# Dependency tracking between the two PSUM banks of a shared pair in the fast layer, through watched engine handles

A Trainium2 kernel in Tile, reviewed for correctness before it was run.

## The reference

~~~python
import numpy as np
import jax
import jax.numpy as jnp
def _softmax(x, axis=-1):
    return jax.nn.softmax(x, axis=axis)
def _gelu(x):
    return jax.nn.gelu(x, approximate=True)
def _silu(x):
    return jax.nn.silu(x)
def _sigmoid(x):
    return jax.nn.sigmoid(x)
def _layernorm(x, axis=-1, eps=1e-05):
    m = jnp.mean(x, axis=axis, keepdims=True)
    v = jnp.var(x, axis=axis, keepdims=True)
    return (x - m) / jnp.sqrt(v + eps)
def _scatter_add(tgt, idx, src, axis=0):
    return tgt.at[idx].add(src)
def _segment_sum(src, seg, n):
    return jax.ops.segment_sum(src, seg, n)
kernel_name = 'mk_seq_preln_d1_jaxref_r4_86b858'
def setup_inputs(seed: int=0):
    np.random.seed(seed)
    _w = jnp.asarray
    def _L0_attn_setup():
        import math
        import jax, jax.numpy as jnp
        import numpy as np
        N_EMBD = 256
        N_HEAD = 16
        HEAD_DIM = N_EMBD // N_HEAD
        def alibi_slopes(n_heads):
            start = 2.0 ** (-2.0 ** (-(math.log2(n_heads) - 3)))
            return np.array([start * start ** i for i in range(n_heads)], dtype=np.float32)
        key = jax.random.key(seed)
        k1, k2, k3 = jax.random.split(key, 3)
        B, T, C = (2, 512, N_EMBD)
        x = jax.random.normal(k1, (B, T, C), dtype=jnp.float32)
        w_attn = jax.random.normal(k2, (3 * C, C), dtype=jnp.float32) * (1.0 / math.sqrt(C))
        w_proj = jax.random.normal(k3, (C, C), dtype=jnp.float32) * (1.0 / math.sqrt(C))
        return {'x': x, 'w_attn': w_attn, 'w_proj': w_proj}
    _L0_attn_in = _L0_attn_setup()
    def _L0_ffn_setup():
        import jax, jax.numpy as jnp
        import numpy as np
        H = 16
        E = 8
        EPS = 1e-05
        def _layernorm(x, g, b):
            mu = jnp.mean(x, axis=-1, keepdims=True)
            var = jnp.mean(jnp.square(x - mu), axis=-1, keepdims=True)
            return (x - mu) * jax.lax.rsqrt(var + EPS) * g + b
        key = jax.random.key(seed)
        T, B, C = (256, 8, 256)
        ks = jax.random.split(key, 12)
        s = 0.02
        return {'x': jax.random.normal(ks[0], (T, B, C), jnp.float32), 'in_proj_w': jax.random.normal(ks[1], (3 * C, C), jnp.float32) * s, 'in_proj_b': jnp.zeros((3 * C,), jnp.float32), 'out_w': jax.random.normal(ks[2], (C, C), jnp.float32) * s, 'out_b': jnp.zeros((C,), jnp.float32), 'ln1_g': jnp.ones((C,), jnp.float32), 'ln1_b': jnp.zeros((C,), jnp.float32), 'router_w': jax.random.normal(ks[3], (E, C), jnp.float32) * s, 'router_b': jnp.zeros((E,), jnp.float32), 'w1': jax.random.normal(ks[4], (E, C, C), jnp.float32) * s, 'b1': jnp.zeros((E, C), jnp.float32), 'w2': jax.random.normal(ks[5], (E, C, C), jnp.float32) * s, 'b2': jnp.zeros((E, C), jnp.float32), 'ln2_g': jnp.ones((C,), jnp.float32), 'ln2_b': jnp.zeros((C,), jnp.float32)}
    _L0_ffn_in = _L0_ffn_setup()
    _d = {'L0_attn_x': _L0_attn_in['x'], 'L0_attn_w_attn': _L0_attn_in['w_attn'], 'L0_attn_w_proj': _L0_attn_in['w_proj'], 'L0_ffn_in_proj_w': _L0_ffn_in['in_proj_w'], 'L0_ffn_in_proj_b': _L0_ffn_in['in_proj_b'], 'L0_ffn_out_w': _L0_ffn_in['out_w'], 'L0_ffn_out_b': _L0_ffn_in['out_b'], 'L0_ffn_ln1_g': _L0_ffn_in['ln1_g'], 'L0_ffn_ln1_b': _L0_ffn_in['ln1_b'], 'L0_ffn_router_w': _L0_ffn_in['router_w'], 'L0_ffn_router_b': _L0_ffn_in['router_b'], 'L0_ffn_w1': _L0_ffn_in['w1'], 'L0_ffn_b1': _L0_ffn_in['b1'], 'L0_ffn_w2': _L0_ffn_in['w2'], 'L0_ffn_b2': _L0_ffn_in['b2'], 'L0_ffn_ln2_g': _L0_ffn_in['ln2_g'], 'L0_ffn_ln2_b': _L0_ffn_in['ln2_b']}
    _x0 = _d['L0_attn_x']
    _d['L0_attn_x'] = jax.random.normal(jax.random.fold_in(jax.random.key(seed), 1), (4, 1024, 256), dtype=_x0.dtype)
    del _x0
    return _d
def reference(L0_attn_x, L0_attn_w_attn, L0_attn_w_proj, L0_ffn_in_proj_w, L0_ffn_in_proj_b, L0_ffn_out_w, L0_ffn_out_b, L0_ffn_ln1_g, L0_ffn_ln1_b, L0_ffn_router_w, L0_ffn_router_b, L0_ffn_w1, L0_ffn_b1, L0_ffn_w2, L0_ffn_b2, L0_ffn_ln2_g, L0_ffn_ln2_b):
    def _L0_attn_ref(x, w_attn, w_proj):
        import math
        import jax, jax.numpy as jnp
        import numpy as np
        N_EMBD = 256
        N_HEAD = 16
        HEAD_DIM = N_EMBD // N_HEAD
        def alibi_slopes(n_heads):
            start = 2.0 ** (-2.0 ** (-(math.log2(n_heads) - 3)))
            return np.array([start * start ** i for i in range(n_heads)], dtype=np.float32)
        B, T, C = x.shape
        H, D = (N_HEAD, HEAD_DIM)
        qkv = x @ w_attn.T
        q, k, v = jnp.split(qkv, 3, axis=-1)
        q = q.reshape(B, T, H, D).transpose(0, 2, 1, 3)
        k = k.reshape(B, T, H, D).transpose(0, 2, 1, 3)
        v = v.reshape(B, T, H, D).transpose(0, 2, 1, 3)
        att = jnp.einsum('bhqd,bhkd->bhqk', q, k) * (1.0 / math.sqrt(D))
        pos = jnp.arange(T)
        rel = pos[None, :] - pos[:, None]
        slopes = jnp.asarray(alibi_slopes(H))[:, None, None]
        causal = rel <= 0
        bias = jnp.where(causal, slopes * rel, -jnp.inf)
        att = att + bias[None]
        att = jax.nn.softmax(att, axis=-1)
        y = jnp.einsum('bhqk,bhkd->bhqd', att, v)
        y = y.transpose(0, 2, 1, 3).reshape(B, T, C)
        return y @ w_proj.T
    def _L0_ffn_ref(x, in_proj_w, in_proj_b, out_w, out_b, ln1_g, ln1_b, router_w, router_b, w1, b1, w2, b2, ln2_g, ln2_b):
        import jax, jax.numpy as jnp
        import numpy as np
        H = 16
        E = 8
        EPS = 1e-05
        def _layernorm(x, g, b):
            mu = jnp.mean(x, axis=-1, keepdims=True)
            var = jnp.mean(jnp.square(x - mu), axis=-1, keepdims=True)
            return (x - mu) * jax.lax.rsqrt(var + EPS) * g + b
        T, B, C = x.shape
        D = C // H
        qkv = x @ in_proj_w.T + in_proj_b
        q, k, v = jnp.split(qkv, 3, axis=-1)
        q = q.reshape(T, B, H, D)
        k = k.reshape(T, B, H, D)
        v = v.reshape(T, B, H, D)
        scale = 1.0 / np.sqrt(D).astype(np.float32)
        scores = jnp.einsum('tbhd,sbhd->bhts', q, k) * scale
        attn = jax.nn.softmax(scores, axis=-1)
        ctx = jnp.einsum('bhts,sbhd->tbhd', attn, v).reshape(T, B, C)
        attn_out = ctx @ out_w.T + out_b
        h = _layernorm(x + attn_out, ln1_g, ln1_b)
        flat = h.reshape(-1, C)
        logits = flat @ router_w.T + router_b
        probs = jax.nn.softmax(logits, axis=-1)
        _, top_i = jax.lax.top_k(probs, 2)
        assign = jnp.max(top_i, axis=-1)
        out = jnp.zeros_like(flat)
        for e in range(E):
            he = jax.nn.gelu(flat @ w1[e].T + b1[e], approximate=False)
            oe = he @ w2[e].T + b2[e]
            out = jnp.where((assign == e)[:, None], oe, out)
        moe_out = out.reshape(T, B, C)
        return _layernorm(h + moe_out, ln2_g, ln2_b)
    x = L0_attn_x
    x = x + _L0_attn_ref(_layernorm(x, axis=-1), L0_attn_w_attn, L0_attn_w_proj)
    x = x + _L0_ffn_ref(_layernorm(x, axis=-1), L0_ffn_in_proj_w, L0_ffn_in_proj_b, L0_ffn_out_w, L0_ffn_out_b, L0_ffn_ln1_g, L0_ffn_ln1_b, L0_ffn_router_w, L0_ffn_router_b, L0_ffn_w1, L0_ffn_b1, L0_ffn_w2, L0_ffn_b2, L0_ffn_ln2_g, L0_ffn_ln2_b)
    return x
~~~

## The kernel before

This version passed the check below.

Parts that the change does not touch are left out, as marked.

~~~python
import math
from contextlib import ExitStack
import concourse.bass as bass
import concourse.tile as tile
from concourse import mybir
from concourse._compat import with_exitstack
F32 = mybir.dt.float32
BF16 = mybir.dt.bfloat16
I32 = mybir.dt.int32
AF = mybir.ActivationFunctionType
ALU = mybir.AluOpType
AX = mybir.AxisListType
PSUM = bass.MemoryType.PSUM
P = 128
B, T, C = 4, 1024, 256
H, D, E = 16, 16, 8
S = 32
G = H // 4
NT = T // P
CC = C // P
QC = 512
EPS = 1e-5
W = 256
PC = W // P
NC = T // W
VD = D + 1
VS = (H - 1) * VD + S + 1
FIRST = (0, 1, 2, 3, 4, 5)
N_COLUMNS = NT * B
N_FIRST = -(-(len(FIRST) * B * P - (E - 1) * (P - 1)) // P)
N_TILES = N_COLUMNS + E - 2
NOWHERE = 1 << 20
STEEP = -400.0
MASKED = -1e30
LEAST, MOST = 1e-15, 1e15
X_BUFS = 10
N_PROBS = 7
TURNED = 2
EARLY = 0
N_OWN = 4
N_GIVEN = 18
N_W1 = 3
HELD_BACK = 5
TILE = (("PE", 2.6), ("DVE", 1.7), ("ACT", 1.9), ("POOL", 2.3))
TILE_HALF, LAG, COPIED, FIRST_BY, W1_THERE, LOAD_W2 = 1.3, 0.2, 1.0, 0.1, 22.0, 10.0
KQ_BUFS = 2
D_SLOT, E_SLOT, E_LATE = 5.6, 2.5, 3.6
EXP_ZERO = -126 * math.log(2.0)
IDENT, MASK_Q, MASK_K, K_ROWS, SLOPES, Q_ROW, IOTA, EARLIER = (
    0, P, 2 * P, 3 * P, 3 * P + T, 3 * P + T + G, 3 * P + T + G + 1, 3 * P + T + G + 1 + E,
)
N_CONST = EARLIER + E * E
B_IN, B_OUT, G1, B1, G2, B2, RB = 0, 3 * C, 4 * C, 5 * C, 6 * C, 7 * C, 8 * C
N_ROWS = 8 * C + E
@with_exitstack
def general_layer(ctx: ExitStack, tc: tile.TileContext, x, wq, wk, wv, wp, w_in, w_out, w_r,
               w1, b1, w2, b2, rows, consts, pick, out):
    nc = tc.nc
    pool = lambda name, bufs, **k: tc.tile_pool(name=name, bufs=bufs, **k)
    keep = ctx.enter_context(pool("keep", 1))
    small = ctx.enter_context(pool("small", 4))
    con = keep.tile([P, N_CONST], F32, tag="con", name="con")
    xs = [keep.tile([P, NT, C], F32, tag=f"x{b}", name=f"x{b}") for b in range(B)]
    x_in = lambda b: x[b].rearrange("(n p) c -> p n c", p=P)
    half = NT // 2
    nc.sync.dma_start(xs[0][:, :half], x_in(0)[:, :half])
    nc.scalar.dma_start(con, consts)
    nc.sync.dma_start(xs[0][:, half:], x_in(0)[:, half:])
    first = ExitStack()
    pad = first.enter_context(pool("pad", 1))
    def load(name, src, shape, engine=nc.sync, into=keep):
        t = into.tile(shape, F32, tag=name, name=name)
        engine.dma_start(t, src)
        return t
    wq_sb = load("wq", wq, [P, CC, G * P], nc.scalar, pad)
# ... lines 76 to 88 left out
    bf = keep.tile([P, 3 * P], BF16, tag="bf", name="bf")
# ... lines 90 to 92 left out
    pick_bf = keep.tile([E, E * P], BF16, tag="pick_bf", name="pick_bf")
    nc.vector.tensor_copy(pick_bf, pick_sb)
    eps = keep.tile([P, 1], F32, tag="eps", name="eps")
# ... lines 96 to 98 left out
    def normalised(dst, src, n, name):
        stats = small.tile([P, NT, 6], F32, tag="stats", name=f"stats_{name}")
        mv = small.tile([P, NT, 2], F32, tag="mv", name=f"mv_{name}")
        rstd = small.tile([P, NT], F32, tag="rstd", name=f"rstd_{name}")
# ... lines 103 to 111 left out
    def flipped(dst, src, psum, tag, name, copy):
        for cc in range(CC):
            pt = psum.tile([P, QC], F32, tag=tag, name=f"{name}_{cc}")
# ... lines 115 to 119 left out
    with first as part:
# ... lines 121 to 125 left out
        ps_m = part.enter_context(pool("ps_m", 1, space=PSUM))
        values, lowest = [], []
        for n in range(2):
            v = pad.tile([P, NT, H, S], F32, tag=f"v{n}", name=f"v{n}")
            nc.gpsimd.memset(v, 0.0)
            nc.gpsimd.memset(v[:, :, :, D:D + 1], 1.0)
            values.append(v)
            m = pad.tile([P, NT, P], F32, tag=f"low{n}", name=f"low{n}")
            nc.gpsimd.memset(m, 0.0)
            lowest.append(m)
        turned, ready = {}, {}
        def prepare(b):
            xt = act.tile([P, CC, T], F32, tag="xt", name=f"xt_{b}")
            turned[b] = xt
            for hf in range(2):
                xn = act.tile([P, half, C], F32, tag="xn", name=f"xn_{b}_{hf}")
                normalised(
                    lambda i: xn[:, i], lambda i: xs[b][:, hf * half + i], half, f"{b}_{hf}"
                )
                yield
# ... lines 146 to 150 left out
            for i in range(NT):
                pm = ps_m.tile([P, QC], F32, tag="m", name=f"vp_{b}_{i}")
# ... lines 153 to 157 left out
                nc.scalar.copy(
                    values[b % 2][:, i, :, 0:D],
                    pm[:, :C].rearrange("p (h d) -> p h d", d=D),
                )
                if i % 2:
                    yield
        def largest(b, g):
            name = f"{b}_{g}"
            xt = turned[b]
            qt = heads.tile([P, T], F32, tag="q", name=f"q_{name}")
            kt = heads.tile([P, T], F32, tag="k", name=f"k_{name}")
            for hf in range(T // QC):
                at = slice(hf * QC, (hf + 1) * QC)
                for w, t in ((wq_sb, qt), (wk_sb, kt)):
                    pm = ps_m.tile([P, QC], F32, tag="m", name=f"qkp_{name}")
                    for cc in range(CC):
# ... lines 174 to 176 left out
                        )
                    if t is qt:
                        nc.vector.tensor_scalar(
                            qt[:, at], pm, 1.0 / math.sqrt(D), con[:, Q_ROW:Q_ROW + 1],
# ... lines 181 to 188 left out
            part_low = small.tile([P, 2, NT, 4], F32, tag="part_low", name=f"low_{name}")
            nc.gpsimd.memset(part_low[:, 1, :half], 3e38)
            for i in range(NT):
                for c in range(i // half + 1):
                    own = c == i // half
                    width = (i % half + 1) * P if own else QC
                    for pair in range(2):
                        ps = ps_s.tile([P, 2, QC], F32, tag="s", name=f"sq_{name}")
                        for j in range(2):
                            r = slice((2 * pair + j) * S, (2 * pair + j + 1) * S)
                            nc.tensor.matmul(
                                ps[:, j, :width], qt[r, i * P:(i + 1) * P],
# ... lines 201 to 207 left out
                        nc.vector.tensor_reduce(
                            part_low[:, c, i, 2 * pair:2 * pair + 2], ps[:, :, :width],
                            AX.X, ALU.max, negate=True,
                        )
# ... lines 212 to 217 left out
            for hf in range(2):
                pm = ps_m.tile([P, QC], F32, tag="m", name=f"mp_{name}")
                for i in range(half):
                    nc.tensor.transpose(
                        pm[:, i * P:(i + 1) * P], m[:, hf * half + i], ident
                    )
                at = slice(hf * QC, (hf + 1) * QC)
# ... lines 225 to 227 left out
        def attend(b, g, ys):
            qt, kt = ready.pop((b, g))
            vt = values[b % 2]
            name = f"{b}_{g}"
            for c in range(T // QC):
                n_k = half * (c + 1)
                pv = ps_v.tile([P, QC], F32, tag="v", name=f"pv_{name}")
                def weigh(kb, off, pair, pt):
                    for j in range(2):
                        h = 2 * pair + j
                        nc.tensor.matmul(
                            pv[h * S:(h + 1) * S, off:], vt[:, kb, 4 * g + h], pt[:, j, off:],
# ... lines 240 to 242 left out
                for kb in range(n_k):
                    own = kb >= half * c
                    off = (kb - half * c) * P if own else 0
                    for pair in range(2):
                        ps = ps_s.tile([P, 2, QC], F32, tag="s", name=f"sk_{name}")
                        for j in range(2):
                            r = slice((2 * pair + j) * S, (2 * pair + j + 1) * S)
                            nc.tensor.matmul(
                                ps[:, j, off:], kt[r, kb * P:(kb + 1) * P],
# ... lines 252 to 257 left out
                        pt = probs.tile([P, 2, QC], F32, tag="p", name=f"p_{name}")
                        nc.scalar.activation(pt[:, :, off:], ps[:, :, off:], AF.Exp)
                        waiting.append((kb, off, pair, pt))
                        if len(waiting) > 2:
                            weigh(*waiting.pop(0))
# ... lines 263 to 265 left out
                yt = act.tile([P, QC], F32, tag="yt", name=f"yt_{name}")
                nc.scalar.copy(yt, pv)
                pm = ps_m.tile([P, 4, 4, S], F32, tag="m", name=f"yp_{name}")
# ... lines 269 to 272 left out
                share = small.tile([P, 4, 4], F32, tag="share", name=f"share_{name}")
# ... lines 274 to 283 left out
        def project(b, ys):
            for c in range(T // QC):
                yc = act.tile([P, CC, QC], F32, tag="yc", name=f"yc_{b}_{c}", bufs=1)
                flipped(yc, ys[c], ps_m, "m", f"ycp_{b}_{c}", nc.vector.tensor_copy)
                for i in range(half):
                    pm = ps_m.tile([P, QC], F32, tag="m", name=f"op_{b}_{c}")
                    for cc in range(CC):
# ... lines 291 to 293 left out
                        )
                    at = xs[b][:, c * half + i]
                    nc.vector.tensor_tensor(at, at, pm[:, :C], ALU.add)
        def ahead(b, g):
# ... lines 298 to 301 left out
        def steps(gen, n):
            for _ in range(n):
                if next(gen, gen) is gen:
                    return
        steps(ahead(0, 0), 1000)
        for b in range(B):
            ys = [
                act.tile([P, half, C], F32, tag="ys", name=f"ys_{b}_{c}", bufs=3)
# ... lines 310 to 317 left out
    with ExitStack() as part:
# ... lines 319 to 324 left out
        w1_sb = wts.tile([P, E, CC, C], F32, tag="w1", name="w1")
        w2_sb = wts.tile([P, E, CC, C], F32, tag="w2", name="w2")
# ... lines 327 to 333 left out
        def front(i):
            st = state[i]
            u = act.tile([P, B, C], F32, tag="u", name=f"u_{i}", bufs=1)
            normalised(lambda t: u[:, t], lambda t: xs[t][:, i], B, f"u_{i}")
            ut = act.tile([P, CC, QC], F32, tag="ut", name=f"ut_{i}")
            flipped(ut, u, ps_t, "t", f"utp_{i}", nc.scalar.copy)
            nc.gpsimd.tensor_tensor(u, u, wide(row(B_OUT)), ALU.add)
            qkv = act.tile([P, B, 3 * C], F32, tag="qkv", name=f"qkv_{i}", bufs=1)
            for t in range(B):
                pq = ps_q.tile([P, 2 * QC], F32, tag="q", name=f"qkvp_{i}_{t}")
# ... lines 344 to 351 left out
            sc = act.tile([P, B, B, H], F32, tag="sc", name=f"sc_{i}")
            for t in range(B):
                pr = act.tile([P, B, C], F32, tag="pr", name=f"pr_{i}_{t}")
# ... lines 355 to 359 left out
            top = small.tile([P, B, H], F32, tag="top", name=f"top_{i}")
# ... lines 361 to 364 left out
            tot = small.tile([P, B, H], F32, tag="tot", name=f"tot_{i}")
# ... lines 366 to 368 left out
            ctx_ = act.tile([P, B, C], F32, tag="ctx", name=f"ctx_{i}", bufs=1)
            for t in range(B):
                pr = act.tile([P, B, C], F32, tag="pr", name=f"pv_{i}_{t}")
# ... lines 372 to 381 left out
            ct = act.tile([P, CC, QC], F32, tag="ut", name=f"ct_{i}")
            flipped(ct, ctx_, ps_t, "t", f"ctp_{i}", nc.scalar.copy)
            for t in range(B):
                pm = ps_t.tile([P, QC], F32, tag="t", name=f"ao_{i}_{t}")
# ... lines 386 to 391 left out
            h = act.tile([P, B, C], F32, tag="h", name=f"h_{i}")
# ... lines 393 to 396 left out
            ht = act.tile([P, CC, QC], F32, tag="ht", name=f"ht_{i}")
            flipped(ht, h, ps_t, "t", f"htp_{i}", nc.scalar.copy)
            pm = ps_t.tile([P, QC], F32, tag="t", name=f"rp_{i}")
# ... lines 400 to 405 left out
            key = small.tile([P, B, E], F32, tag="key", name=f"key_{i}")
            best = small.tile([P, B], F32, tag="best", name=f"best_{i}")
# ... lines 408 to 414 left out
            before = act.tile([P, B, E, E], F32, tag="before", name=f"before_{i}", bufs=1)
            equal = act.tile([P, B, E, E], F32, tag="equal", name=f"equal_{i}", bufs=1)
            other = key.unsqueeze(2).to_broadcast([P, B, E, E])
            own = key.unsqueeze(3).to_broadcast([P, B, E, E])
            nc.vector.tensor_tensor(before, other, own, ALU.is_gt)
            nc.vector.tensor_tensor(equal, other, own, ALU.is_equal)
            flat = lambda a: a.rearrange("p t e f -> p t (e f)")
            nc.vector.tensor_tensor(
# ... lines 423 to 425 left out
            rank = small.tile([P, B, E], F32, tag="rank", name=f"rank_{i}")
            nc.vector.tensor_reduce(rank, before, AX.X, ALU.add)
            iota = wide(con[:, IOTA:IOTA + E])
            nc.vector.tensor_scalar(rank, rank, 1.5, None, ALU.is_lt)
            nc.vector.tensor_tensor(rank, rank, iota, ALU.mult)
            nc.vector.tensor_reduce(best, rank, AX.X, ALU.max)
            hot = small.tile([P, B, E], BF16, tag="hot", name=f"hot_{i}")
            nc.vector.tensor_tensor(hot, iota, each_e(best), ALU.is_equal)
            pm = ps_t.tile([P, QC], F32, tag="t", name=f"hp_{i}")
# ... lines 435 to 438 left out
            hot_t = act.tile([E, QC], F32, tag="hot_t", name=f"hot_t_{i}")
            hot_bf = act.tile([E, QC], BF16, tag="hot_bf", name=f"hot_bf_{i}")
# ... lines 441 to 444 left out
        def experts(i):
# ... lines 446 to 448 left out
            for e in range(E):
                pb = ps_t.tile([P, QC], F32, tag="t", name=f"pick_{i}_{e}")
# ... lines 451 to 453 left out
                he = act.tile([P, CC, QC], F32, tag="he", name=f"he_{i}_{e}", bufs=E)
                for fc in range(CC):
                    ph = ps_h.tile([P, QC], F32, tag="h", name=f"hid_{i}_{e}_{fc}")
# ... lines 457 to 461 left out
                    ge = act.tile([P, QC], F32, tag="ge", name=f"ge_{i}_{e}_{fc}", bufs=3)
                    at = e * CC + fc
                    nc.scalar.activation(ge, ph, AF.Gelu, bias=b1_sb[:, at:at + 1])
                    nc.vector.tensor_tensor(he[:, fc], ge, pb, ALU.mult)
                st["he"].append(he)
                yield
            h = st["h"]
            for t in range(B):
                po = ps_o.tile([P, QC], F32, tag="o", name=f"moe_{i}_{t}")
# ... lines 471 to 481 left out
            o = act.tile([P, B, C], F32, tag="o", name=f"o_{i}", bufs=1)
# ... lines 483 to 485 left out
            for t in range(B):
                nc.gpsimd.tensor_tensor(o[:, t], o[:, t], xs[t][:, i], ALU.add)
            nc.sync.dma_start(
                out.rearrange("t (i p) c -> i p t c", p=P)[i], o
            )
            st.clear()
        for _ in front(0):
            pass
        for i in range(NT):
            nxt = front(i + 1) if i + 1 < NT else iter(())
            for n, _ in enumerate(experts(i)):
                if n % 3 == 0:
                    next(nxt, None)
            for _ in nxt:
                pass
@with_exitstack
def fast_layer(ctx: ExitStack, tc: tile.TileContext, odd, x, wq, wk, wv, wp, w_in, w_out, w_r,
               w1, b1, w2, b2, rows, consts, pick, out):
    nc = tc.nc
    pool = lambda name, bufs, **k: tc.tile_pool(name=name, bufs=bufs, **k)
    keep = ctx.enter_context(pool("keep", 1))
    small = ctx.enter_context(pool("small", 4))
    dram = ctx.enter_context(pool("dram", 1, space=bass.MemoryType.DRAM))
    xpool = ctx.enter_context(pool("xpool", X_BUFS))
    fact = ctx.enter_context(pool("fact", 1))
    ends = ctx.enter_context(pool("ends", 1))
    ctx.enter_context(tc.manual_schedule())
    attention = ExitStack()
    pad = attention.enter_context(pool("pad", 1))
    act = attention.enter_context(pool("act", 1))
    probs = attention.enter_context(pool("probs", N_PROBS))
    ps_s = attention.enter_context(pool("ps_s", 4, space=PSUM))
    def const(name, shape, dtype=F32, into=keep):
        return into.tile(shape, dtype, tag=name, name=name)
    def load(name, src, shape, engine=nc.sync, into=keep):
        t = const(name, shape, into=into)
        engine.dma_start(t, src)
        return t
    half_of = []
    tail_banks = []
    def pair_of_banks(name):
        half_of.clear()
        return ps_s.tile([P, 2, QC], F32, tag="s", name=name)
    def bank(name):
        if tail_banks:
            return tail_banks[0].tile([P, QC], F32, tag="m", name=name)
        if half_of:
            return half_of.pop()
        pair = pair_of_banks(name)
        half_of.append(pair[:, 1])
        return pair[:, 0]
    batches = [(c, b) for c in range(NC) for b in range(B)]
    units = [(n, 0, PC if n < (NC - 1) * B else 1) for n in range(NC * B)]
    units += [(n, i, 1) for i in range(1, PC) for n in range((NC - 1) * B, NC * B)]
    last_unit = len(units) - 1
    xs = {}
    def load_x(n):
        c, b = batches[n]
        t = xpool.tile([P, PC, C], F32, tag="x", name=f"x_{c}_{b}")
        nc.sync.dma_start(
            t, x[b].rearrange("(n p) c -> p n c", p=P)[:, PC * c:PC * (c + 1)]
        )
        xs[c, b] = t
    low_con = load("low_con", consts[:, SLOPES:], [P, N_CONST - SLOPES], nc.scalar)
    con = lambda at, n=1: low_con[:, at - SLOPES:at - SLOPES + n]
    load_x(0)
    ident = load("ident", consts[:, IDENT:IDENT + P], [P, P], nc.scalar)
    slotted = fact.tile([P, 2, CC, G * P], F32, tag="qkv", name="slotted")
# ... lines 554 to 563 left out
    mask = fact.tile([P, P], F32, tag="sc", name="mask")
# ... lines 565 to 584 left out
    pos = fact.tile([P, T], F32, tag="pr", name="pos", bufs=2)
# ... lines 586 to 590 left out
    nc.gpsimd.tensor_copy(q_pos, pos[:, :W])
    values = [const(f"v{n}", [P, NT, VS], into=pad) for n in range(2)]
    own_e_i = const("own_e_i", [P, 1], I32)
    nc.vector.tensor_single_scalar(own_e_i, number_i, E - 1, op=ALU.bitwise_and)
# ... lines 595 to 599 left out
    is_one = const("is_one", [P, 1])
    nc.vector.tensor_scalar(is_one, number, float(D + 1), None, ALU.is_equal)
    at_block = const("at_block", [P, NT])
    steep = const("steep", [P, NT])
    for i in range(NT):
        nc.vector.tensor_scalar(at_block[:, i:i + 1], number, float(D + 2 + i), None, ALU.is_equal)
    nc.vector.tensor_scalar(steep, at_block, STEEP, None, ALU.mult)
    other = const("other", [P, 1])
    k_by = const("k_by", [P, G])
    nc.vector.tensor_scalar(other, at_row, 4.0, None, ALU.mult)
    nc.vector.tensor_scalar(k_by, con(SLOPES, G), other, None, ALU.mult)
    nc.vector.tensor_scalar(other, at_row, -1.0, 1.0, ALU.mult, ALU.add)
    slots = [const(f"slots{g}", [P, W + T], into=pad) for g in range(G)]
    def key_rows(g, lo, hi, engine):
        engine.tensor_scalar(
            slots[g][:, W + lo:W + hi], pos[:, lo:hi], k_by[:, g:g + 1], is_one, ALU.mult, ALU.add
        )
        if g == 0:
            for i in range(lo // P, hi // P):
                late = slots[g][:, W + i * P + P // 2:W + (i + 1) * P]
                engine.tensor_scalar(late, late, at_block[:, i:i + 1], None, ALU.add)
    def query_rows(c, g):
        qt = slots[g][:, :W]
        nc.vector.tensor_scalar(qt, q_pos, float(c * W), other, ALU.add, ALU.mult)
        nc.vector.tensor_scalar(qt, qt, at_row, q_by[:, g:g + 1], ALU.add, ALU.mult)
        if g == 0:
            for n in range(PC):
                early = qt[:, n * P:n * P + P // 2]
                i = PC * c + n
                nc.vector.tensor_scalar(early, early, steep[:, i:i + 1], None, ALU.add)
    def norm_tiles(name, tag=""):
        return [
            small.tile([P, B] + shape, F32, tag=kind + tag, name=f"{kind}_{name}")
# ... lines 633 to 638 left out
    def norm_end(tiles, n):
        _, mv, rstd = tiles
        nc.vector.tensor_scalar(rstd[:, :n], mv[:, :n, 1], EPS, None, ALU.add)
        return mv, rstd
    def norm_stats(src, n, name, tag=""):
# ... lines 644 to 651 left out
    def norm_apply(dst, src, n, mv, rstd, name, scalar=False):
        if scalar:
            shift = small.tile([P, B], F32, tag="shift", name=f"shift_{name}")
# ... lines 655 to 666 left out
    k_of = [dram.tile([C, W + T], F32, tag=f"k_{b}", name=f"k_{b}") for b in range(B)]
    v_of = [dram.tile([P, NT, VS], F32, tag=f"v_{b}", name=f"v_{b}") for b in range(B)]
    y_of, r_of = (
        [
            dram.tile(shape + [size * P], F32, tag=f"{name}_{u}", name=f"{name}_{u}")
# ... lines 672 to 677 left out
    for n, i, size in units:
        sums.append(all_sums[:, at:at + size * H])
        at += size * H
    wqk = const("wqk", [P, 2, CC, C], into=pad)
    held = {}
    def x_norm(n, stage):
# ... lines 684 to 689 left out
        else:
            xn = act.tile([P, PC, C], F32, tag="xn", name=f"xn_{n}")
            norm_apply(lambda i: xn[:, i], src, PC, *held.pop(("norm", n)), f"x_{n}")
            held["xn", n] = xn
    def turn(n):
        xn = held.pop(("xn", n))
        xt = act.tile([P, CC, W], F32, tag="xt", name=f"xt_{n}", bufs=2)
        pm = bank(f"xtp_{n}")
        for cc in range(CC):
            for i in range(PC):
# ... lines 700 to 705 left out
    def project_qk(n, half):
        c, b = batches[n]
        xt = held["xt", n]
        pm = bank(f"qkp_{n}_{half}")
        for k in range(2):
            for cc in range(CC):
                nc.tensor.matmul(
                    pm[:, k * W:(k + 1) * W], wqk[:, k, cc, half * P:(half + 1) * P],
                    xt[:, cc], start=cc == 0, stop=cc == CC - 1,
                )
        kq = act.tile([P, 2, W], F32, tag=f"kq{half}", name=f"kq_{n}_{half}", bufs=KQ_BUFS)
        nc.vector.tensor_copy(kq.rearrange("p k w -> p (k w)"), pm)
        rows_ = slice(half * P, (half + 1) * P)
        if c == 0:
            held["kq", n, half] = kq
            nc.sync.dma_start(k_of[b][rows_, :2 * W], kq.rearrange("p k w -> p (k w)"))
        else:
            own = k_of[b][rows_, :W]
            both = bass.AP(own.tensor, own.offset, [own.ap[0], ((c + 1) * W, 2), (1, W)])
            nc.sync.dma_start(both, kq)
    def value(n):
        c, b = batches[n]
        xt, vt = held.pop(("xt", n)), values[b % 2]
        pm = bank(f"vp_{n}")
        for i in range(PC):
            for cc in range(CC):
# ... lines 732 to 741 left out
    def load_values(u):
# ... lines 743 to 745 left out
        if known:
            nc.sync.dma_start(values[b % 2][:, :known], v_of[b][:, :known])
    def fill_slots(u, g):
        n, i, _ = units[u]
# ... lines 750 to 772 left out
    def score(u, g, r):
# ... lines 774 to 790 left out
        for pair in range(2):
            pt = probs.tile([P, 2, QC], F32, tag="p", name=f"p_{name}_{pair}")
            nc.scalar.activation(
                pt[:, :, :width], ps[pair][:, :, :width], AF.Exp, scale=1.0 / math.sqrt(D)
            )
            pts.append(pt)
        if own:
            for pt in pts:
# ... lines 799 to 806 left out
    def weigh(rounds_):
        parts = []
        for u, g, r, pts in rounds_:
            if not parts or parts[-1][0] != (u, g):
                parts.append(((u, g), []))
            parts[-1][1].append((r, pts))
        pm = pair_of_banks("pv_{}_{}_{}".format(*rounds_[0][:3]))[:, 0]
        for k, ((u, g), of_part) in enumerate(parts):
            n, i, size = units[u]
            c, b = batches[n]
            vt = values[b % 2]
            pv = pm[:, k * W:k * W + size * P]
            blocks = [
# ... lines 820 to 833 left out
        for k, ((u, g), of_part) in enumerate(parts):
# ... lines 835 to 837 left out
            if of_part[0][0] == 0 and g % 2 == 0:
                held["yt", g // 2] = ends.tile(
# ... lines 840 to 857 left out
    def invert(u):
        width = units[u][2] * H
        inverse = small.tile([P, H * W // P], F32, tag="inverse", name=f"inverse_{u}", bufs=2)
# ... lines 861 to 864 left out
    def load_y(u):
        width = units[u][2] * P
        yc, su = (
            ends.tile([P, CC, W], F32, tag=tag, name=f"{tag}_{u}", bufs=2)[:, :, :width]
# ... lines 869 to 885 left out
    def project(u):
        yc, _ = held.pop(("y", u))
        pm = bank(f"op_{u}")
        for i in range(units[u][2]):
            for cc in range(CC):
# ... lines 891 to 900 left out
    def load_slotted():
        held["wp"] = []
        for pair in range(G // 2):
            w = xpool.tile([P, 2, C], F32, tag="x", name=f"wp_slots{pair}")
            nc.gpsimd.memset(w, 0.0)
            for j in range(4):
                nc.sync.dma_start(
                    w[j * S:j * S + D],
                    wp[:, pair].rearrange("(g j d) c -> j d g c", g=2, d=D)[j],
                )
            held["wp"].append(w)
    def normalise(g):
        if g % 2 == 0:
            held["yn", g // 2] = ends.tile([P, 2, W], F32, tag="su", name=f"yn_{g}", bufs=2)
        yt, yn = (held[k, g // 2][:, g % 2, :P] for k in ("yt", "yn"))
        pm = bank(f"sum_{g}")[:, :P]
        nc.tensor.matmul(pm, slot_sum, yt, start=True, stop=True)
        nc.vector.reciprocal(yn, pm)
        nc.vector.tensor_tensor(yn, yn, yt, ALU.mult)
    def project_slots():
        pm = bank(f"op_{last_unit}")
        for g in range(G):
            nc.tensor.matmul(
# ... lines 924 to 927 left out
    def numbered(name, shape, pattern, up=0, base=0, dtype=F32, into=keep):
        n = const(name + "_i", shape, I32, into)
        nc.gpsimd.iota(n, pattern=pattern, base=base, channel_multiplier=up)
        if dtype is I32:
            return n
        t = const(name, shape, dtype, into)
# ... lines 934 to 944 left out
    def prepare():
        nc.vector.tensor_scalar(lower, mask, -1.0, None, ALU.is_lt)
        nc.vector.memset(ones_bf, 1.0)
        nc.vector.memset(one_e, 1.0)
# ... lines 949 to 952 left out
    class Routing:
        def __init__(self):
            self.placed = 0
        def prepare(self):
            self.so_far = const("so_far", [P, E], BF16)
            nc.vector.memset(self.so_far, 0.0)
            self.rows_of = dram.tile([N_COLUMNS * P, 2 * C], F32, tag="rows", name="rows")
# ... lines 960 to 970 left out
        def split(self, lo, hi):
            flat = self.rank.rearrange("p k t -> p (k t)")[:, lo:hi]
            whole = keep.tile([P, hi - lo], I32, tag="whole", name=f"whole{lo}")
# ... lines 974 to 996 left out
        def count_first(self):
            pm = bank("counts")
            nc.tensor.matmul(pm[:, :E], ones_bf, self.so_far, start=True, stop=True)
            count = keep.tile([P, E], F32, tag="count", name="count")
            nc.vector.tensor_scalar(count, pm[:, :E], float(P - 1), None, ALU.subtract)
            some = len(FIRST) * B
            full = keep.tile([P, E, some], F32, tag="full", name="full")
# ... lines 1004 to 1010 left out
        def count_all(self, hot):
            self.all = bank("counts_all")[:, :E]
            for k, of_one in enumerate([self.so_far] + [hot[:, t] for t in range(B)]):
                nc.tensor.matmul(self.all, ones_bf, of_one, start=k == 0, stop=k == B)
        def looked_up(self, dst, own, of_expert, name):
            n = own.shape[1]
            told = keep.tile([P, N_COLUMNS, E], F32, tag="looked", name=name)[:, :n]
            nc.vector.tensor_tensor(
                told, own, of_expert.unsqueeze(1).to_broadcast([P, n, E]), ALU.mult
            )
            nc.vector.tensor_reduce(dst, told, AX.X, ALU.add)
        def past(self, lo, hi, until, name):
            n = hi - lo
            past = keep.tile([P, N_TILES, E], F32, tag="past", name="past_" + name)[:, :n]
# ... lines 1025 to 1072 left out
        def tabulate_rest(self):
            lo, hi = N_COLUMNS - B, N_COLUMNS
            whole = keep.tile([P, E], I32, tag="count", name="whole_all")
            nc.vector.tensor_scalar(whole, self.all, float(P - 1), None, ALU.add)
            nc.vector.tensor_single_scalar(whole, whole, 7, op=ALU.logical_shift_right)
            tiles = const("tiles1", [P, E])
# ... lines 1079 to 1083 left out
            nc.vector.tensor_tensor_scan(until, one_e, rest, 0.0, ALU.mult, ALU.add)
            nc.vector.tensor_scalar(until, until, self.until[:, E - 1:E], None, ALU.add)
            before = const("before1", [P, E])
            nc.vector.tensor_tensor(before, until, tiles, ALU.subtract)
# ... lines 1088 to 1107 left out
        def tabulate(self, n, first, end, tile_of, whose):
# ... lines 1109 to 1112 left out
            in_tile = keep.tile([P, 3 * most], BF16, tag="in_tile", name=f"in_tile{n}")
# ... lines 1114 to 1124 left out
            if n == 0:
                nc.vector.tensor_scalar(
                    in_tile[:, :, 1], in_tile[:, :, 2], row_no, None, ALU.mult
                )
            else:
# ... lines 1130 to 1136 left out
            if n == 0:
                who = table("who_f", [P, 3, n_tiles])
                yield "D", 1.2
                pm = bank("who_first")[:, :3 * n_tiles].rearrange("p (a n) -> p a n", n=n_tiles)
                for k in range(columns_):
                    nc.tensor.matmul(
# ... lines 1143 to 1146 left out
            else:
                at_place, n_first = late["at_place"], len(FIRST) * B
                self.spread(at_place[:, B:], N_COLUMNS - B, N_COLUMNS)
                pm = bank("who")[:, :3 * n_tiles].rearrange("p (a n) -> p a n", n=n_tiles)
                for k in range(columns_):
                    nc.tensor.matmul(
# ... lines 1153 to 1184 left out
            t.chosen = table("chosen", [P, n_tiles], BF16)
            nc.vector.tensor_scalar(t.chosen, at_w, own_e, None, ALU.is_equal)
            t.at_w = table("at_w", [P, n_tiles], I32)
            nc.vector.tensor_scalar(at_w, at_w, 1.0, -1.0, ALU.max, ALU.add)
            nc.vector.tensor_scalar(t.at_w, at_w, float(CC * C), None, ALU.mult)
            tiles_to_do.extend(Tile(t, j) for j in range(n_tiles))
            tables.append(t)
# ... lines 1192 to 1197 left out
    def prepare_biases(stage):
        if stage == 0:
            b1_rows = fact.tile([E, C], F32, tag="equal", name="b1_rows")
# ... lines 1201 to 1204 left out
            b2_rows = fact.tile([E, C], F32, tag="before", name="b2_rows")
            nc.scalar.dma_start(b2_rows, b2)
            b_row = fact.tile([1, 2 * C], F32, tag="u", name="b_row", bufs=2)
# ... lines 1208 to 1220 left out
        rest = fact.tile([n, width], F32, tag="pr", name="rest", bufs=2)
        nc.vector.tensor_copy(rest, src)
        pieces = fact.tile([n, 3, width], BF16, tag="turned", name="pieces", bufs=TURNED)
# ... lines 1224 to 1229 left out
    def prepare_router(stage):
        gain, shift, b_out, b_v = (columns[:, k].unsqueeze(2) for k in range(4))
        if stage == 0:
# ... lines 1233 to 1237 left out
            router["turned"] = fact.tile([P, CC, C], F32, tag="ctx", name="turned_w")
# ... lines 1239 to 1246 left out
            flat = router["flat"] = fact.tile(
# ... lines 1248 to 1254 left out
        if stage == 2:
# ... lines 1256 to 1261 left out
            passed = fact.tile([P, C + E], F32, tag="ctx", name="passed")
# ... lines 1263 to 1291 left out
    def front(i, fact, more, last):
# ... lines 1293 to 1300 left out
        u_ = fact.tile([P, B, C + E], F32, tag="u", name=f"u_{i}", bufs=1 + more)
# ... lines 1302 to 1306 left out
        def flipped(src, name):
            dst = fact.tile(
# ... lines 1309 to 1328 left out
        qkv = fact.tile([P, B, 3 * C + E], F32, tag="qkv", name=f"qkv_{i}")
# ... lines 1330 to 1355 left out
        sc = fact.tile([P, B, B, H], F32, tag="sc", name=f"sc_{i}")
        for t in range(B):
# ... lines 1358 to 1360 left out
            pr = fact.tile([P, B, C], F32, tag="pr", name=f"pr_{i}_{t}", bufs=2)
# ... lines 1362 to 1367 left out
        top = small.tile([P, B, H], F32, tag="top", name=f"top_{i}", bufs=1)
# ... lines 1369 to 1376 left out
        tot = small.tile([P, B, H], F32, tag="tot", name=f"tot_{i}", bufs=1)
# ... lines 1378 to 1380 left out
        def weighted(t):
            pr = fact.tile([P, B, C], F32, tag="pr", name=f"pv_{i}_{t}", bufs=2)
# ... lines 1383 to 1389 left out
        if last:
            ct = fact.tile(
# ... lines 1392 to 1411 left out
        else:
            ctx_ = fact.tile([P, B, C], F32, tag="ctx", name=f"ctx_{i}")
# ... lines 1414 to 1440 left out
        taken = small.tile([P, B, E], F32, tag="taken", name=f"taken_{i}", bufs=2)
# ... lines 1442 to 1455 left out
        key = small.tile([P, B, E], F32, tag="key", name=f"key_{i}", bufs=2)
        best = small.tile([P, B], F32, tag="best", name=f"best_{i}", bufs=2)
# ... lines 1458 to 1466 left out
        before = fact.tile([P, B, E, E], F32, tag="before", name=f"before_{i}")
        equal = fact.tile([P, B, E, E], F32, tag="equal", name=f"equal_{i}")
# ... lines 1469 to 1478 left out
        rank = small.tile([P, B, E], F32, tag="rank", name=f"rank_{i}", bufs=2)
# ... lines 1480 to 1485 left out
        hot = small.tile([P, B, E], BF16, tag="hot", name=f"hot_{i}", bufs=2)
# ... lines 1487 to 1511 left out
        here = small.tile([P, E], F32, tag="here", name=f"here_{i}")
# ... lines 1513 to 1521 left out
    class Tile:
        def __init__(self, table, j):
            self.table, self.j, self.name = table, j, f"{table.n}_{j}"
            self.w1 = self.w2 = None
# ... lines 1526 to 1548 left out
        def copy_w1(self):
# ... lines 1550 to 1554 left out
            self.w1 = late["work"].tile(
# ... lines 1556 to 1560 left out
        def stages(self):
            work, ps, j, name = late["work"], late["ps"], self.j, self.name
            pt = ps.tile([P, CC, P], F32, tag="t", name=f"mtp_{name}")
            for cc in range(CC):
                nc.tensor.transpose(pt[:, cc], self.hx[:, cc * P:(cc + 1) * P], ident)
            mt = work.tile([P, CC, P], F32, tag="mt", name=f"mt_{name}")
# ... lines 1567 to 1577 left out
            ph = ps.tile([P, CC, P], F32, tag="h", name=f"hid_{name}")
# ... lines 1579 to 1588 left out
            ge = work.tile([P, CC, P], F32, tag="ge", name=f"ge_{name}")
            nc.scalar.activation(ge, ph, AF.Gelu)
            yield
            if late["n_oe"] % 2 == 0:
                if late["wide"] and late["n_oe"] % 4:
                    late["oe"] = bank(f"oe_{name}").rearrange("p (k c) -> p k c", c=C)
                else:
                    late["oe"] = ps.tile([P, 2, C], F32, tag="o", name=f"oe_{name}", bufs=3)
# ... lines 1597 to 1607 left out
    def finish_tiles(two):
# ... lines 1609 to 1620 left out
        for k, t in enumerate(two):
            o = late["work"].tile([P, C], F32, tag="o", name=f"o_{t.name}", bufs=4)
# ... lines 1623 to 1642 left out
    class Experts:
        def __init__(self):
            self.step, self.fetched = 0, []
            self.n_fetched = self.n_finished = 0
# ... lines 1647 to 1691 left out
    class Running:
        def __init__(self, stages):
            self.stages, self.slot, self.was, self.ready = stages, -9, None, 0.0
            self.next()
# ... lines 1696 to 1749 left out
    def at_D(k, cost, what):
        of_D.setdefault(k, []).append((cost, what))
    def slots_of(n, half):
        return lambda: [fill_slots(n, 2 * half + k) for k in range(2)]
    for u, (n, i, size) in enumerate(units):
# ... lines 1755 to 1831 left out
    def score_next(k):
        u, g, r = rounds[k]
        waiting.append((u, g, r, score(u, g, r)))
        if r == n_rounds(u) - 1 and u < last_unit:
            to_fill.append((u + 1, g))
# ... lines 1837 to 1880 left out
    for k in range(EARLY, N_GIVEN):
        if k < EARLY + X_BUFS - B - G // 2:
            given.append(xpool.tile([P, 2 * C], F32, tag="x", name=f"given{k}"))
# ... lines 1884 to 1891 left out
    good = ends.tile([P, B * NT * H], F32, tag="yc", name="good", bufs=2)
    n_good = small.tile([P, 1], F32, tag="n_good", name="n_good")
    n_bad = small.tile([P, 1], BF16, tag="n_bad", name="n_bad")
# ... lines 1895 to 1902 left out
    late["at_place"] = ends.tile([P, 2 * B, P], BF16, tag="su", name="at_places", bufs=2)
# ... lines 1904 to 1969 left out
def tile_layer(ctx: ExitStack, tc: tile.TileContext, *args):
    nc = tc.nc
    flag = ctx.enter_context(tc.tile_pool(name="flag", bufs=1))
    odd = flag.tile([P, 1], I32, tag="odd", name="odd")
# ... lines 1974 to 2000 left out
def kernel(**inputs):
# ... lines 2002 to 2035 left out
    args = [
        nc.dram_tensor(k, v.shape, mybir.dt.from_np(v.dtype), kind="ExternalInput").ap()
        for k, v in arrays.items()
    ]
    args.append(nc.dram_tensor("out_0_dram", (B, T, C), F32, kind="ExternalOutput").ap())
# ... lines 2041 to 2045 left out
~~~

## The change

`bank()` hands out the two 2 KiB banks of one `[P, 2, QC]` PSUM tile to two unrelated users, and a tracker that treats the pair as one object can make one user wait for the other. The change wraps the tensor, vector and scalar engines so that every instruction touching such a pair is recorded under the bank it uses. For each two instructions on different engines and in different banks of a pair, it declares that no dependency exists. The order within one bank and the release of the whole pair stay with the framework.

~~~diff
--- before.py
+++ after.py
@@ -497,12 +497,41 @@
                 if n % 3 == 0:
                     next(nxt, None)
             for _ in nxt:
                 pass
+class Watched:
+    def __init__(self, engine, told):
+        self.engine, self.told = engine, told
+    def __getattr__(self, name):
+        made = getattr(self.engine, name)
+        def issue(*args, **kwargs):
+            ins = made(*args, **kwargs)
+            self.told(ins, [a for a in (*args, *kwargs.values()) if hasattr(a, "tensor")])
+            return ins
+        return issue if callable(made) else made
+class Core:
+    def __init__(self, nc, told):
+        self.nc = nc
+        self.tensor, self.vector, self.scalar = (
+            Watched(e, told) for e in (nc.tensor, nc.vector, nc.scalar)
+        )
+    def __getattr__(self, name):
+        return getattr(self.nc, name)
 @with_exitstack
 def fast_layer(ctx: ExitStack, tc: tile.TileContext, odd, x, wq, wk, wv, wp, w_in, w_out, w_r,
                w1, b1, w2, b2, rows, consts, pick, out):
-    nc = tc.nc
+    halves = {}
+    def told(ins, operands):
+        for ap in operands:
+            seen = halves.get(ap.tensor.name)
+            if seen is None:
+                continue
+            half = ap.offset % (2 * QC) // QC
+            for other in seen[1 - half]:
+                if other.engine != ins.ins.engine:
+                    tc.declare_no_dep(ins.ins, other, reason="another bank of the pair")
+            seen[half].append(ins.ins)
+    nc = Core(tc.nc, told)
     pool = lambda name, bufs, **k: tc.tile_pool(name=name, bufs=bufs, **k)
     keep = ctx.enter_context(pool("keep", 1))
     small = ctx.enter_context(pool("small", 4))
     dram = ctx.enter_context(pool("dram", 1, space=bass.MemoryType.DRAM))
@@ -531,8 +560,9 @@
             return tail_banks[0].tile([P, QC], F32, tag="m", name=name)
         if half_of:
             return half_of.pop()
         pair = pair_of_banks(name)
+        halves[pair.tensor.name] = [], []
         half_of.append(pair[:, 1])
         return pair[:, 0]
     batches = [(c, b) for c in range(NC) for b in range(B)]
     units = [(n, 0, PC if n < (NC - 1) * B else 1) for n in range(NC * B)]
~~~

## The check

The check is the build for the chip, then a run in the instruction-level simulator with its race detector on. The run must end, and the outputs must be finite and agree with the reference within bounds. The ways it can end:

A. it passes
B. a data race: two accesses to the same memory (SBUF, PSUM or DRAM) that nothing orders, a PSUM bank conflict among them
C. a semaphore race: a wait that different increments can meet, or an increment or clear that is not ordered with a wait and can change what the wait sees
D. deadlock or hang: instructions wait on each other for ever, whether the build finds the cycle, the simulator stops, or the run times out
E. NaN or inf turns up in an output or on the way
F. wrong values: finite, but they differ from the reference by more than the check allows
G. a read of memory that was never written or still holds another tile's data, or an access out of bounds
H. the build refuses the kernel: no space, an operand or instruction that the hardware rules do not allow, or a check of the builder such as low-precision accumulation
I. the chip stops the program with an error

## The review, before the run

**Are the halves disjoint?** `ps_s` holds four tiles of `[P, 2, QC]` F32. A half is 512 × 4 B = 2 KiB, and four pairs fill the eight banks. The Trainium skill's PSUM page places collisions per bank and quadrant, and a `first_mm` clear stays within one bank. PE writing `pair[:, 1]` while DVE or ACT reads `pair[:, 0]` is therefore legal.

**Half classification.** `half = ap.offset % (2 * QC) // QC`. A tile row is 1024 elements, so a partition offset drops out of the modulus. Columns 0–511 give 0 and columns 512–1023 give 1. Visible users stay inside one half: `pm[:, k * W:(k + 1) * W]` ends at 512, and `bank(...)[:, :E]` and the `who` views are smaller. A 16-bit view would count in other units: half 1 would start at 1024 and be classed as 0. No visible use of `bank()` changes dtype, but some of its users are among the omitted lines.

**Accesses that span both banks.** `score` uses whole pairs and `weigh` takes `pair_of_banks(...)[:, 0]` directly. Neither enters `halves`, because only `bank()` registers a pair, so the full-width exponentials keep all their edges. The `tail_banks` path is not registered either.

**Stale names.** `halves[pair.tensor.name] = [], []` resets the lists at each new pair. The names in `turn`, `project_qk`, `value`, `project` and `normalise` carry `n`, `u`, `half` or `g`. `op_{last_unit}` appears in `project_slots`, and could also come from `project(u)` if that ran for the last unit. Even then the reset starts fresh lists.

**Order within a bank.** In `project_qk`, PE writes `pm` and DVE's `tensor_copy` reads it. Both fall in the same half, and only `seen[1 - half]` is walked, so this edge is never declared away. Pairs on one engine are skipped too.

**Slot reuse.** The next tile in the slot waits on the release of the old one, which depends on all accessors. The declarations join two accessors of one tile and never touch a release. `pair_of_banks` clears `half_of`, so a second half cannot be handed out after a newer pair exists.

**Least trusted place: an edge that carried a real order transitively.** Take PE write A in half 0, PE write C in half 1, then ACT read B of half 0. If the history kept only C as last writer, B's sole wait would be on C. Declaring (B, C) away would then leave A→B unordered. Likewise, a half-0 reader dropped from the history by a half-1 write could be missed by a later write. This needs a history that forgets across banks. The tracker is described as working at bank level, where A remains half 0's writer and B keeps its own edge. Visible users also follow a write-then-evacuate pattern, without rewriting a half after its read.

**Wrapper.** `Watched.__getattr__` forwards the call and returns the original instruction. `Core` sets fixed engine attributes and delegates the rest, so `gpsimd` and `sync` are unchanged. `ins.ins` is touched only for operands found in `halves`. A builder method returning `None` would fail there. Existing code already uses `own.tensor` and `own.offset` on tile slices, and calls view methods directly on tiles.

**Deadlock and semaphores.** Removing edges cannot add a cycle. No semaphore is written by hand here. The DRAM traffic in `k_of`, `v_of` and `y_of` is tracked through its own tiles and does not rely on PSUM edges.

**Numerics and initialisation.** The instructions, operands and program order are the same as in the passing version, so the arithmetic is unchanged. No new read of unwritten memory appears.

**Build.** `tc.declare_no_dep` receives raw instructions and is called after issue, under `manual_schedule`. A refusal there, such as a signature mismatch, is the remaining build risk.

Chances: A 0.63, B 0.17, C 0.02, D 0.03, E 0.01, F 0.02, G 0.02, H 0.09, I 0.01.

Forecast: A

## The result

The version failed with a data race.

~~~text
RaceCondition: Single-core race (core 0)
READ(xt_0_270) without proper synchronization with prior op WRITE(xt_0_270) which is Activation instruction #10, but this READ is only synchronized with Activation instructions through #9.
Prior Instruction I-276 : ACT TensorCopy wait:S[PE_49]>=4 out=[dt.float32@xt_0_270_set:[[512, 128], [1, 512]]] in=[dt.float32@xtp_0_271_set:[[1024, 128], [1, 512]]]  update:S[Activation_49]++1
Current Instruction I-295 :  PE Matmult wait:S[Activation_49]>=1 out=[dt.float32@xtp_0_271_set+512:[[1024, 128], [1, 256]]] in=[dt.float32@xt_0_270_set:[[512, 128], [1, 256]], dt.float32@wqk_216_set:[[1024, 128], [1, 128]]] start_tensor_calc=True stop_tensor_calc=False tile_size=(128, 128) tile_position=(0, 0) 
~~~

## The repair

A later version passed the same check. Against the failing version:

~~~diff
--- before.py
+++ after.py
@@ -514,28 +514,34 @@
         self.tensor, self.vector, self.scalar = (
             Watched(e, told) for e in (nc.tensor, nc.vector, nc.scalar)
         )
     def __getattr__(self, name):
         return getattr(self.nc, name)
 @with_exitstack
 def fast_layer(ctx: ExitStack, tc: tile.TileContext, odd, x, wq, wk, wv, wp, w_in, w_out, w_r,
                w1, b1, w2, b2, rows, consts, pick, out):
     halves = {}
+    def span(ap):
+        row = ap.ap[0][0]
+        lo = ap.offset % row if row else ap.offset
+        return ap.tensor.name, lo, lo + sum((n - 1) * step for step, n in list(ap.ap)[1:])
     def told(ins, operands):
-        for ap in operands:
-            seen = halves.get(ap.tensor.name)
-            if seen is None:
-                continue
-            half = ap.offset % (2 * QC) // QC
-            for other in seen[1 - half]:
-                if other.engine != ins.ins.engine:
+        spans = [span(ap) for ap in operands]
+        mine = [(seen, lo // QC) for name, lo, _ in spans for seen in [halves.get(name)] if seen]
+        spans = [s for s in spans if s[0] not in halves]
+        for seen, half in mine:
+            for other, theirs in seen[1 - half]:
+                if other.engine != ins.ins.engine and not any(
+                    a == b and lo <= up and down <= hi
+                    for a, lo, hi in spans for b, down, up in theirs
+                ):
                     tc.declare_no_dep(ins.ins, other, reason="another bank of the pair")
-            seen[half].append(ins.ins)
+            seen[half].append((ins.ins, spans))
     nc = Core(tc.nc, told)
     pool = lambda name, bufs, **k: tc.tile_pool(name=name, bufs=bufs, **k)
     keep = ctx.enter_context(pool("keep", 1))
     small = ctx.enter_context(pool("small", 4))
     dram = ctx.enter_context(pool("dram", 1, space=bass.MemoryType.DRAM))
     xpool = ctx.enter_context(pool("xpool", X_BUFS))
     fact = ctx.enter_context(pool("fact", 1))
     ends = ctx.enter_context(pool("ends", 1))
     ctx.enter_context(tc.manual_schedule())
~~~

## Why

**The fault.** `told` decides by PSUM bank and engine alone, but the declaration acts on a pair of whole instructions:

`tc.declare_no_dep(ins.ins, other, reason="another bank of the pair")`

The call names two instructions and no tile. If those two also share an SBUF tile, that dependency goes with the PSUM one. The loop looks only at operands found in `halves`; every other operand is skipped by `continue` and never compared.

**Order of events.**

1. `turn` for n = 0 calls `bank(f"xtp_{n}")`. The tool names the pair `xtp_0_271`, and `turn` holds half 0.
2. I-276 on ACT copies half 0 into `xt_0_270`, all 512 columns. `told` stores it in `seen[0]`. Its wait `S[PE_49]>=4` fits the 2 × 2 trips of the loops over `cc` and `i` in `turn`.
3. `project_qk` takes `xt = held["xt", n]` and calls `bank`. `half_of` still holds `pair[:, 1]`, so it gets half 1 of the same pair. The message shows this as output `xtp_0_271_set+512`.
4. I-295 is the matmul with k = 0, cc = 0, half = 0. Output +512 is the first column block of the half, `xt` is read from column 0, `wqk` from offset 0, and `start_tensor_calc=True` marks cc = 0.
5. For I-295, `half` is 512 % 1024 // 512 = 1. The loop walks `seen[0]`, finds I-276, sees ACT against PE, and declares no dependency.

The banks really are independent. But I-276 writes `xt_0_270` columns 0–511 and I-295 reads columns 0–255 of it. That read-after-write was the order that mattered, and it was declared away.

I-295 keeps only `S[Activation_49]>=1`. The checker says this covers Activation instructions through #9, while the write is #10. Which instruction #9 is, and the semaphore's value when I-276 increments it, are not shown.

**The repair.** The cure has three parts:

- `span` gives each operand's tensor name and first and last column.
- `spans` keeps the operands that are not tracked pairs, and `seen[half].append((ins.ins, spans))` stores them with the instruction.
- The added `not any(a == b and lo <= up and down <= hi ...)` refuses the declaration when the two instructions overlap in any such operand.

For I-295 against I-276 the test compares `xt_0_270` 0–255 with 0–511. They overlap, no declaration is made, and the real wait returns. The matmul with cc = 1 reads columns 256–511 and is kept in order too.

The repair restores the order and does not quiet the checker. The test ignores partitions and does not tell reads from writes, and both omissions err toward keeping edges that are not needed, as when two instructions merely read one constant.

Replacing `ap.offset % (2 * QC) // QC` with `lo // QC` gives the same half for a row of 1024 elements and has nothing to do with the fault. Splitting the loop through `mine` only makes room for the new test.

**Not settled.** The message reports one race, so how many other pairs lost a real edge is not shown. `value` also reads `xt` while taking a bank, but its place in the order of `bank` calls is in omitted lines. The transitive case raised in the review is neither shown nor needed here.

## On a chip

It would probably do harm: PE could read `xt` before ACT has written it and project wrong queries and keys for the first batch, with nothing in the visible code to hold it back. This rests on the Trainium skill's page "Trainium Architecture — The Big Picture", which says that engines run in parallel, synchronise only through semaphores, and that unsynchronised access to the same memory is a real hazard; no chip run is shown.

## The review in hindsight

The review checked the PSUM side thoroughly but did not compare the instructions' SBUF operands. The gap lies beside "The declarations join two accessors of one tile and never touch a release." That sentence is true, but the review does not ask what other memory two such accessors share. "The DRAM traffic … does not rely on PSUM edges" asks whether other memory needs PSUM edges; the needed question was whether a PSUM declaration removes edges on other memory.

The visible code answers it. `declare_no_dep(ins.ins, other, ...)` has no tile argument, and `told` skips every operand outside `halves`. `turn` allocates `xt` beside `pm = bank(f"xtp_{n}")`, and `project_qk` reads `held["xt", n]` while writing its own `bank(...)`. Two successive `bank` calls can give the two halves of one pair, so producer and consumer of `xt` can fall on opposite banks. The copy itself is in omitted lines, but the chain is visible without it.

The least trusted place was rightly the removal of edges, and B got 0.17, but the mechanism offered there was a transitive loss through the tracker's history. The loss was direct. The findings on disjoint halves and same-bank order stand.

## What to carry to other kernels

When code declares that two instructions do not depend on each other, compare all their operands, and not just the buffer whose false dependency is to be removed. Users of the two halves of a shared buffer can be consecutive stages, so the one that evacuates the first half may produce the input of the one that fills the second. Keep the edge whenever the two overlap in any other tile; here that test let the version pass.
